# A change to a kernel

A Trainium2 kernel in raw Bass for eight cores. Each change is traced through the code before it is run; then its result is given, and at the end why.

## The inputs

From the reference program:

~~~python
kernel_name = 'mk_prb_d1_jaxref_2048_7d9f79'
def setup_inputs(seed: int = 0):
    np.random.seed(seed)
    _w = jnp.asarray
    def _L0_attn_setup():
        import jax, jax.numpy as jnp
        import numpy as np
        C = 8.0
        B, S, D = (4, 4096, 2048)
        key = jax.random.key(seed)
        k1, k2, k3, k4 = jax.random.split(key, 4)
        x = jax.random.normal(k1, (B, S, D), dtype=jnp.float32)
        std = 1.0 / np.sqrt(D)
        Wa = jax.random.normal(k2, (D, D), dtype=jnp.float32) * std
        Wx = jax.random.normal(k3, (D, D), dtype=jnp.float32) * std
        ba = jnp.zeros((D,), dtype=jnp.float32)
        bx = jnp.zeros((D,), dtype=jnp.float32)
        u = jax.random.uniform(k4, (D,), minval=0.9, maxval=0.999, dtype=jnp.float32)
        Lam = -jnp.log(u ** (-1.0 / C) - 1.0)
        return {'x': x, 'Wa': Wa, 'Wx': Wx, 'ba': ba, 'bx': bx, 'Lam': Lam}
    _L0_attn_in = _L0_attn_setup()
    def _L0_ffn_setup():
        import jax, jax.numpy as jnp
        import numpy as np
        RANK = 64
        SCALING = 1.0 / RANK
        TEMPERATURE = 1.0
        key = jax.random.key(seed)
        k_x, k_a, k_b, k_w = jax.random.split(key, 4)
        B_, S, D = (4, 2048, 2048)
        E, R, O = (8, RANK, 2048)
        x = jax.random.normal(k_x, (B_, S, D), dtype=jnp.float32)
        A = jax.random.normal(k_a, (E, R, D), dtype=jnp.float32) * (1.0 / np.sqrt(D))
        Bw = jax.random.normal(k_b, (E, O, R), dtype=jnp.float32) * 0.02
        Wr = jax.random.normal(k_w, (E, D), dtype=jnp.float32) * (1.0 / np.sqrt(D))
        br = jnp.zeros((E,), dtype=jnp.float32)
        return {'x': x, 'A': A, 'B': Bw, 'Wr': Wr, 'br': br}
    _L0_ffn_in = _L0_ffn_setup()
    _d = {
        "L0_attn_x": _L0_attn_in["x"],
        "L0_attn_Wa": _L0_attn_in["Wa"],
        "L0_attn_Wx": _L0_attn_in["Wx"],
        "L0_attn_ba": _L0_attn_in["ba"],
        "L0_attn_bx": _L0_attn_in["bx"],
        "L0_attn_Lam": _L0_attn_in["Lam"],
        "L0_ffn_A": _L0_ffn_in["A"],
        "L0_ffn_B": _L0_ffn_in["B"],
        "L0_ffn_Wr": _L0_ffn_in["Wr"],
        "L0_ffn_br": _L0_ffn_in["br"],
    }
    _x0 = _d["L0_attn_x"]
    _d["L0_attn_x"] = jax.random.normal(jax.random.fold_in(jax.random.key(seed), 1), (8, 2048, 2048), dtype=_x0.dtype)
    del _x0
    return _d
~~~

## The kernel

This version passes the check below. Parts that the changes do not touch are left out, as marked.

~~~python
import numpy as np
from contextlib import ExitStack
import concourse.bass as bass
import concourse.mybir as mybir
from concourse.bass_utils import run_bass_kernel_spmd
F32 = mybir.dt.float32
BF16 = mybir.dt.bfloat16
F16 = mybir.dt.float16
AF = mybir.ActivationFunctionType
ALU = mybir.AluOpType
AX = mybir.AxisListType.X
S = 2048
D = 2048
ER = 512
EPS = 1e-5
XS = 128.0
NC = 2
NR = 5
LA = 4
# ... lines 20 to 27 left out
class Queue:
# ... lines 29 to 32 left out
    def need(self, toks):
        for t in toks:
# ... lines 35 to 40 left out
            if self.met.get(id(sem), 0) < v:
                self.met[id(sem)] = v
                self.items.append(("wait", sem.h, v))
    def op(self, name, *args, after=(), inc=True, **kw):
        self.need(after)
        if inc:
            tok = self.sem.bump(1)
            self.items.append(("op", name, args, kw, self.sem.h, 1))
            return tok
        self.items.append(("op", name, args, kw, None, 0))
        return None
    def dma(self, out, in_, sem, after=()):
        self.need(after)
        tok = sem.bump(16)
        self.items.append(("dma", out, in_, sem.h))
        return tok
# ... lines 57 to 61 left out
            "stt": lambda: e.scalar_tensor_tensor,
            "scan": lambda: e.tensor_tensor_scan,
            "copy": lambda: e.tensor_copy, "memset": lambda: e.memset,
# ... lines 65 to 79 left out
def build_nc():
    nc = bass.Bass("TRN2", target_bir_lowering=False)
    def din(name, shape, dt=F32):
        return nc.dram_tensor(name, shape, dt, kind="ExternalInput").ap()
# ... lines 84 to 92 left out
    brb_d = din("brb", [128, 32])
    id_d = din("ident", [128, 128])
    on_d = din("ones", [128, 128])
    sel_d = din("selr", [128, 8])
    out = nc.dram_tensor("out", [D, S], F32, kind="ExternalOutput").ap()
    ad = nc.dram_tensor("ad", [16, 128, 1024], BF16, kind="Internal").ap()
    xnd = nc.dram_tensor("xnd", [D, 1024], F32, kind="Internal").ap()
    hgd = nc.dram_tensor("hgd", [2, 4, 128, 2048], BF16, kind="Internal").ap()
    top = ExitStack()
    def newsem(name):
        return Sem(top.enter_context(nc.semaphore(name)))
    def sb(name, shape, dt=F32):
        return top.enter_context(nc.sbuf_tensor(name, shape, dt))
    ident = sb("identf", [128, 128])
    ones = sb("onesf", [128, 128])
    selr = sb("selrf", [128, 8])
    brb = sb("brbf", [128, 32])
    ba = sb("ba_s", [128, 16])
    bx = sb("bx_s", [128, 16])
    lam = sb("lam_s", [128, 16])
    cng = sb("cng", [128, 16])
    epsb = sb("epsb", [128, 1])
    wrhl = sb("wrhl", [128, 512], BF16)
    car = sb("car", [128, 16])
    st6 = sb("st6", [128, 24])
    mv = [sb(f"mv{c}", [128, 16]) for c in range(NC)]
    sd = sb("sd", [128, 8])
# ... lines 120 to 137 stand in the diff
    btb = sb("btb", [128, 2048], BF16)
    wf = [sb(f"wf{j}", [128, 1024]) for j in range(6)]
    ch = [sb(f"ch{j}", [128, 512]) for j in range(19)]
    aux = [sb(f"aux{j}", [128, 512]) for j in range(2)]
    bank = [top.enter_context(nc.psum_tensor(f"pb{j}", [128, 512], F32))
            for j in range(8)]
    PE = Queue(newsem("q_pe"))
    ACT = Queue(newsem("q_act"))
    DVE = Queue(newsem("q_dve"))
    POOL = Queue(newsem("q_pool"))
    SP = Queue(newsem("q_sp"))
    def xc(j, kt, lo=False):
        t = xl[j] if lo else xh[j]
        return t[:, kt * 512:kt * 512 + 512]
    def ks(kt):
        return slice(kt * 128, kt * 128 + 128)
    def tcols(c, tb):
        return slice(c * 1024 + tb * 512, c * 1024 + tb * 512 + 512)
# ... lines 156 to 161 stand in the diff
    s_ar = [newsem(f"s_ar{j}") for j in range(16)]
    s_ad = [newsem(f"s_ad{j}") for j in range(16)]
    s_nd = [newsem(f"s_nd{j}") for j in range(2)]
    s_out = [newsem(f"s_out{j}") for j in range(4)]
    s_rg = [newsem(f"s_rg{j}") for j in range(NR)]
    s_aux = [newsem(f"s_aux{j}") for j in range(2)]
    s_stg = [newsem(f"s_stg{j}") for j in range(2)]
    x_ok = [[None] * 8 for _ in range(7)]
    x_free = [None] * 7
    row_free = [[None] * 8 for _ in range(7)]
    hg_ok = {}
    wf_free = [[] for _ in range(6)]
    ring_free = [[] for _ in range(NR)]
    ch_free = [[] for _ in range(19)]
# ... lines 176 to 199 stand in the diff
        if j == 0:
            w.append(st_hist.get("aggr"))
        t = DVE.op("bn_stats", st6[:, 6 * j:6 * j + 6], buf, after=w)
        if j == 3:
            st_hist["aggr"] = DVE.op("bn_aggr", mv[c][:, 2 * i:2 * i + 2],
                                     st6[:], after=[t])
            st_hist[(c, i)] = st_hist["aggr"]
# ... lines 207 to 213 stand in the diff
        for i in range(4):
            k = 8 * tb + 2 * i
            DVE.op("tensor_scalar", BCM[:, ks(i)], ident[:], mv[c][:, k:k + 1],
                   None, ALU.mult, after=w)
            r = DVE.op("tensor_scalar", BCR[:, ks(i)], ident[:], rs[:, i:i + 1],
                       XS, ALU.mult, ALU.mult, after=[r])
        st_hist["dg"] = r
        return r
    def bcast(dg):
# ... lines 223 to 229 left out
        bank_free[4], bank_free[5] = [m], [r]
        return [m, r]
    wh = [half(wf[j // 2], j % 2) for j in range(12)]
    XB = wh[:8]
    xb_free = {j: [] for j in range(8)}
    xb_idle = list(range(8))
    def xb_next():
        b = xb_idle.pop(0)
        return b, XB[b]
# ... lines 239 to 249 stand in the diff
    tmp_ok = [None] * 8
# ... lines 251 to 284 stand in the diff
    tr_done = {}
    def xn_tile(tb, i, hf):
        t = (xh if i < 2 else xl)[XN[tb][hf]]
# ... lines 288 to 306 stand in the diff
                   rsx[:, i:i + 1], ALU.mult, ALU.mult, after=[r])
# ... lines 308 to 331 stand in the diff
        b, B12 = xb_next()
        t = ACT.op("activation", B12, bank[0][:], AF.Copy, after=[p1, xb_free[b]])
        bank_free[0] = [t]
        f1, f2 = combos(kt, B12, t, bank[2][:], p2)
        xb_give(b, f1)
        bank_free[2] = f2
    nd_ok = {}
    x1_ld, x2_ld = {}, {}
    def xn_load(tb, kt):
        b, v = xb_next()
        ld = SP.dma(v, xnd[ks(kt), tb * 512:tb * 512 + 512], s_wh[b],
                    after=[xb_free[b], nd_ok[tb, kt]])
        return b, v, ld
# ... lines 345 to 351 stand in the diff
        (b1, B12, l1), (b2, B22, l2) = x2_ld[kt]
        f1, f2 = combos(kt, B12, l1, B22, l2)
        xb_give(b1, f1)
        xb_give(b2, f2)
    KORD = [k for i in range(8) for k in (i, i + 8)]
    HB = (4, 5, 6, 7)
    RB = 3
    AST = (0, 1, 2)
    rg = [half(r[:].bitcast(F32), j) for r in ring for j in range(2)]
    btf = btb[:].bitcast(F32)
    AR = [x.bitcast(BF16) for x in
          rg[0:4] + wh[8:12] + [half(btf, 0), half(btf, 1)] + rg[4:10]]
    a_ld, a_ok, a_done, ad_ok = {}, {}, {}, {}
    ar_free = [[] for _ in range(16)]
    def a_load(n):
        f = AST[n % 3]
        kt = KORD[n]
# ... lines 369 to 378 stand in the diff
    def a_again(n):
        a_ok[n] = [SP.dma(AR[n], ad[n], s_ar[n], after=[ad_ok[n], ar_free[n]])]
    h_mov = []
    h_done = {}
    def h_step(c, tb, n):
        kt = KORD[n]
        if n == 0:
            h_mov.clear()
        hi, lo = half(AR[n], 0), half(AR[n], 1)
# ... lines 388 to 395 left out
        for e in range(4):
            for i, (w, m) in enumerate(((hi, mh), (hi, ml), (lo, mh))):
                p = PE.op("matmul", bank[HB[e]][:], w[:, ks(e)], m,
# ... lines 399 to 402 left out
                          inc=(i == 2 and (e == 3 or n == 15)))
# ... lines 404 to 406 left out
        ar_free[n] = [p] + ([ad_ok[n]] if c == 0 else [])
        if n % 4 == 3:
            for i in range(2):
                for g in range(4):
                    k, m0, m1 = h_mov[n - 3 + g]
                    r = PE.op("matmul", bank[RB][32 * g:32 * g + 32, :],
                              wrhl[:, k * 32:k * 32 + 32], m1 if i else m0,
# ... lines 414 to 502 stand in the diff
        y = u % 2 == 1
        ITEMS.append((u, "P6"))
        ITEMS += [(u, "H0")] if y else []
        ITEMS.append((u, "P5"))
        ITEMS += [(u, "H1")] if y else []
        ITEMS.append((u, "P7"))
        ITEMS += [(u, "H2")] if y else []
# ... lines 510 to 515 left out
    NP = len(ITEMS)
# ... lines 517 to 522 left out
    def gate_phase(c, background):
        slot_n[0] = 0
        roles = {0: {"A11": 4, "A12": 5, "A21": 0, "A22": 1, "S1": 2, "S2": 3}}
# ... lines 526 to 529 left out
        ld, made, idle, split_tok, slot, prod, post = {}, {}, {}, {}, {}, {}, {}
# ... lines 531 to 537 left out
        def combine(q):
            if q >= NP:
                return
            u, name = ITEMS[q]
            r = roles[u]
            if name == "P6":
                t = DVE.op("tensor_tensor", wf[r["S1"]][:], wf[r["A21"]][:],
                           wf[r["A22"]][:], ALU.add,
                           after=[ld[u, "A21"], ld[u, "A22"],
                                  idle.get((u, "S1")), wf_free[r["S1"]]])
                made[u, "S1"] = t
                made[u, "S2"] = DVE.op("tensor_tensor", wf[r["S2"]][:],
                                       wf[r["S1"]][:], wf[r["A11"]][:],
                                       ALU.subtract,
                                       after=[t, ld[u, "A11"],
                                              idle.get((u, "S2")),
                                              wf_free[r["S2"]]])
                wf_free[r["S1"]] = wf_free[r["S2"]] = []
            if name == "P7":
                made[u, "S3"] = DVE.op("tensor_tensor", wf[r["A21"]][:],
                                       wf[r["A11"]][:], wf[r["A21"]][:],
                                       ALU.subtract, after=[made[u, "S1"]])
            if name == "P3":
                made[u, "S4"] = DVE.op("tensor_tensor", wf[r["A12"]][:],
# ... lines 562 to 572 stand in the diff
            if name[0] == "H":
                kb = int(name[1])
                hg_ld[u, kb] = SP.dma(ring[s][:], hgd[c, kb], s_rg[s],
# ... lines 576 to 591 stand in the diff
                if name == "P4":
                    for x in range(6):
                        wf_free[x] = [h, p, made[u, "S4"]] + split_tok[u, "P3"]
                return
            if name == "P5":
                load(n, "A11", [h, p])
            if name == "P7":
                load(n, "A12", [made[u, "S3"], made[u, "S2"], split_tok[u, "P1"]])
                load(n, "A21", [h, p])
            if name == "P3":
                load(n, "A22", [made[u, "S4"], split_tok[u, "P6"]])
# ... lines 603 to 608 stand in the diff
            hi, lo = ring[s][:, 0:1024], ring[s][:, 1024:2048]
            if name[0] == "H":
                kb = int(name[1])
                for o in range(2):
                    bh = btb[:, o * 1024 + kb * 128:o * 1024 + kb * 128 + 128]
                    bl = btb[:, o * 1024 + 512 + kb * 128:
                             o * 1024 + 512 + kb * 128 + 128]
                    for tb in range(2):
                        b = YBK[2 * o + tb]
                        mh, ml = half(hi, tb), half(lo, tb)
                        for i, (wt, m) in enumerate(((bh, mh), (bh, ml), (bl, mh))):
                            p = PE.op("matmul", bank[b][:], wt, m,
# ... lines 621 to 625 left out
                                      inc=(i == 2 and (kb == 3 or (o == 1 and tb == 1))))
# ... lines 627 to 674 left out
        a_t, s_t, sx_t, i_t, r_t, h_t, u_t, y_ok, bt_ok = (
            {}, {}, {}, {}, {}, {}, {}, {}, {})
# ... lines 677 to 746 left out
        def after_product(q):
# ... lines 748 to 756 left out
            if not isx:
# ... lines 758 to 780 left out
                elif name == "P3":
                    t = add_out(u, "P3", S2B, AB[1])
                    a_t[1] = sig(AB[1], ch[AB[1]][:], ba, h1, t)
                elif name == "P4":
                    t = sig(AB[2], bank[u % 2][:], ba, h2, prod[u, "P4"])
                    bank_free[u % 2] = [t]
                    a_t[2] = t
                    for blk, ht in ((0, h1), (3, h2), (1, h1), (2, h2)):
# ... lines 789 to 795 stand in the diff
                i_add = add_out(u, "P2", S1B, IB[0])
                for blk in range(4):
                    s_t[blk] = ACT.op("activation", ch[SB[blk]][:],
                                      ch[AB[blk]][:], AF.Square,
                                      after=[a_t[blk], ch_free[SB[blk]]])
                    ch_free[SB[blk]] = []
                i_t[0] = i_add
            elif name == "P6":
                for blk in range(4):
# ... lines 805 to 808 left out
                    s_t[blk] = ACT.op("activation", ch[SB[blk]][:],
                                      ch[SB[blk]][:], AF.Sqrt, scale=-1.0,
                                      bias=1.0, after=[s_t[blk]])
# ... lines 812 to 842 left out
                    stores()
                    scan(hp, 3)
                    finish(hp, 3)
                    stores()
        done = [0]
# ... lines 848 to 921 stand in the diff
                load(0, "A22", None)
            h_step(c, 1, n)
            if n == 8:
# ... lines 925 to 964 stand in the diff
    loaded = []
    aux_at = [0, 0]
    bc = {"tb": 0, "stage": 0, "tok": None, "last": []}
    def later_tokens(t, wa):
        while loaded and loaded[0][2] <= t - 2:
            task, b, _, ld = loaded.pop(0)
            if task[0] == "st":
# ... lines 972 to 985 left out
        tb = bc["tb"]
# ... lines 987 to 995 left out
        for b in range(2):
# ... lines 997 to 999 left out
            if bc["stage"] == 2 and norms[tb]:
                _, kt = norms[tb].pop(0)
                ld = SP.dma(aux[b][:], xT[ks(kt), tcols(1, tb)], s_aux[b],
                            after=[aux_free[b]])
                loaded.append((("nm", tb, kt), b, t, ld))
            elif todo:
# ... lines 1006 to 1008 left out
                ld = SP.dma(aux[b][:], xin[row:row + 128,
                                           (n % 4) * 512:(n % 4) * 512 + 512],
                            s_aux[b], after=[aux_free[b]])
                loaded.append((task, b, t, ld))
    tails = {}
    bgt = [0]
# ... lines 1015 to 1021 stand in the diff
            if name == "P7":
                for j in range(8):
                    xb_free[j] = list(wf_free[j // 2])
                for n in range(8):
# ... lines 1026 to 1031 stand in the diff
                for n in (4, 5, 6, 7):
                    ar_free[n] = list(wf_free[4 + (n - 4) // 2])
# ... lines 1034 to 1056 stand in the diff
        for q in range(NP):
            step(q)
    for p in range(6):
# ... lines 1060 to 1083 stand in the diff
    for i in range(2):
        SP.need([(s_stg[i], s_stg[i].n)])
    for i in range(16):
        POOL.need([(s_ad[i], s_ad[i].n)])
    for i in range(2):
        POOL.need([(s_nd[i], s_nd[i].n)])
# ... lines 1090 to 1116 left out
    lam = np.asarray(inputs["L0_attn_Lam"], f32)
# ... lines 1118 to 1123 left out
    selr = np.zeros((128, 8), f32)
# ... lines 1125 to 1136 left out
        "brb": np.ascontiguousarray(np.tile(br.reshape(1, 8), (128, 4))),
# ... lines 1138 to 1152 left out
~~~

## The check

Each version is built for the chip and then run in the instruction-level simulator with its race detector on. The run must end, and the outputs must be finite and agree with the reference within bounds. A version can fail by a data race, a semaphore race, a deadlock, NaN or inf, wrong values, a read of memory that it has not written, or a refusal by the build. The simulator fills memory that was never written with NaN and refuses most reads of bytes that still belong to an earlier tile.

## Change 1, to the kernel above

~~~diff
--- before.py
+++ after.py
@@ -120,18 +120,18 @@
     rs = sb("rs", [128, 8])
     rsx = sb("rsx", [128, 8])
     nbx = sb("nbx", [128, 8])
-    g_lt = sb("g_lt", [128, 32])
-    g_ls = sb("g_ls", [128, 32])
-    g_ex = sb("g_ex", [128, 32])
-    g_pr = sb("g_pr", [128, 32])
-    g_pm = sb("g_pm", [128, 32])
-    g_c1 = sb("g_c1", [128, 32])
-    g_c2 = sb("g_c2", [128, 32])
-    g_g = sb("g_g", [128, 32])
-    g_mx = sb("g_mx", [128, 4])
-    g_sm = sb("g_sm", [128, 4])
-    g_rc = sb("g_rc", [128, 4])
-    g_tm = sb("g_tm", [128, 4])
+    g_lt = sb("g_lt", [128, 64])
+    g_ls = sb("g_ls", [128, 64])
+    g_ex = sb("g_ex", [128, 64])
+    g_pr = sb("g_pr", [128, 64])
+    g_pm = sb("g_pm", [128, 64])
+    g_c1 = sb("g_c1", [128, 64])
+    g_c2 = sb("g_c2", [128, 64])
+    g_g = sb("g_g", [128, 64])
+    g_mx = sb("g_mx", [128, 8])
+    g_sm = sb("g_sm", [128, 8])
+    g_rc = sb("g_rc", [128, 8])
+    g_tm = sb("g_tm", [128, 8])
     xh = [sb(f"xh{j}", [128, 4096], F16) for j in range(7)]
     xl = [sb(f"xl{j}", [128, 4096], F16) for j in range(7)]
     ring = [sb(f"ring{j}", [128, 2048], BF16) for j in range(NR)]
@@ -156,6 +156,7 @@
     def half(t, j):
         return t[:, j * 512:j * 512 + 512]
     s_cst = newsem("s_cst")
+    s_id = newsem("s_id")
     s_wf = [newsem(f"s_wf{j}") for j in range(6)]
     s_wh = [newsem(f"s_wh{j}") for j in range(12)]
     s_ch = [newsem(f"s_ch{j}") for j in range(18)]
@@ -176,24 +177,30 @@
     aux_free = [[], []]
     bank_free = [[] for _ in range(8)]
     btb_free = []
-    for t, d in ((ident, id_d), (ones, on_d), (selr, sel_d), (brb, brb_d),
+    id_ok = SP.dma(ident[:], id_d, s_id)
+    eps_ok = DVE.op("memset", epsb[:], EPS)
+    z = DVE.op("memset", wrhl[:], 0.0)
+    sq0 = ACT.op("activation", sd[:, 0:1], epsb[:], AF.Sqrt, after=[eps_ok])
+    for t, d in ((ones, on_d), (selr, sel_d), (brb, brb_d),
                  (ba, ba_d), (bx, bx_d), (lam, lam_d)):
         cst = ACT.dma(t[:], d, s_cst)
     wrf = ch[17]
     wr_ld = ACT.dma(wrf[:, 0:128], wr_d, s_ch[17])
-    eps_ok = DVE.op("memset", epsb[:], EPS)
-    e1 = ACT.op("activation", cng[:], lam[:], AF.Exp, scale=-1.0, after=[cst])
-    e2 = ACT.op("activation", lam[:], cng[:], AF.Ln, bias=1.0, after=[e1])
-    cng_ok = ACT.op("activation", cng[:], lam[:], AF.Copy, scale=-8.0, after=[e2])
-    z = DVE.op("memset", wrhl[:], 0.0)
     def wr_view(o):
         return bass.AP(wrhl, o, [[512, 128], [32, 16], [1, 8]])
-    wr_src = bass.AP(wrf, 0, [[512, 128], [8, 16], [1, 8]])
-    wr1 = ACT.op("activation", wr_view(0), wr_src, AF.Copy, after=[wr_ld, z])
-    wr_ok = DVE.op("tensor_tensor", wr_view(8), wr_src, wr_view(0),
-                   ALU.subtract, after=[wr_ld, wr1])
-    ch_free[17] = [wr_ok]
-    sq0 = ACT.op("activation", sd[:, 0:1], epsb[:], AF.Sqrt, after=[eps_ok])
+    late = {}
+    def router_weights():
+        src = bass.AP(wrf, 0, [[512, 128], [8, 16], [1, 8]])
+        t = ACT.op("activation", wr_view(0), src, AF.Copy, after=[wr_ld, z])
+        p = DVE.op("tensor_tensor", wr_view(8), src, wr_view(0), ALU.subtract,
+                   after=[wr_ld, t])
+        ch_free[17] = [p]
+        late["wr"] = [t, p]
+    def decay_rates():
+        t = ACT.op("activation", cng[:], lam[:], AF.Exp, scale=-1.0, after=[cst])
+        t = ACT.op("activation", lam[:], cng[:], AF.Ln, bias=1.0, after=[t])
+        late["cng"] = ACT.op("activation", cng[:], lam[:], AF.Copy, scale=-8.0,
+                             after=[t])
     st_hist = {}
     def stat_sum(c, i, j, buf, ld):
         w = [ld]
@@ -207,7 +214,7 @@
         return t
     BCM, BCR = ch[7], ch[18]
     def bcast_diag(c, tb, free):
-        w = [st_hist[(c, 4 * tb + 3)], st_hist.get("dg"), cst, free]
+        w = [st_hist[(c, 4 * tb + 3)], st_hist.get("dg"), id_ok, free]
         var = bass.AP(mv[c], 8 * tb + 1, [[16, 128], [2, 4]])
         t = ACT.op("activation", sd[:, 0:4], var, AF.Sqrt, bias=epsb[:], after=w)
         r = DVE.op("reciprocal", rs[:, 0:4], sd[:, 0:4], after=[t])
@@ -239,11 +246,12 @@
     def xb_give(b, toks):
         xb_free[b] = list(toks)
         xb_idle.append(b)
-    def split(src, ready, j, kt):
-        w = [ready, x_free[j], row_free[j][kt]]
-        t = ACT.op("activation", xc(j, kt), src, AF.Copy, after=w)
+    def cast(src, ready, j, kt):
+        return ACT.op("activation", xc(j, kt), src, AF.Copy,
+                      after=[ready, x_free[j], row_free[j][kt]])
+    def residue(src, t, j, kt):
         p = DVE.op("tensor_tensor", xc(j, kt, True), src, xc(j, kt),
-                   ALU.subtract, after=w + [t])
+                   ALU.subtract, after=[t, x_free[j], row_free[j][kt]])
         x_ok[j][kt] = [t, p]
         return [t, p]
     TMP = (3, 4, 5, 6, 7, 8, 9, 10)
@@ -251,34 +259,44 @@
     chx = [t[:].bitcast(F16) for t in ch]
     def tmp_view(kt, lo):
         return half(chx[TMP[kt]], 1 if lo else 0)
+    owed = []
+    def pay():
+        while owed:
+            owed.pop(0)()
     def combos(kt, B12, n1, B22, n2):
         w = [n1, ch_free[TMP[kt]]]
-        t = ACT.op("activation", tmp_view(kt, False), B12, AF.Copy, after=w)
-        d12 = DVE.op("tensor_tensor", tmp_view(kt, True), B12,
-                     tmp_view(kt, False), ALU.subtract, after=w + [t])
-        tmp_ok[kt] = [t, d12]
-        s22 = split(B22, n2, 6, kt)
+        c12 = ACT.op("activation", tmp_view(kt, False), B12, AF.Copy, after=w)
+        c22 = cast(B22, n2, 6, kt)
         b3, T1 = xb_next()
         q = DVE.op("tensor_tensor", T1, B12, xc(0, kt), ALU.subtract,
                    after=[n1, xb_free[b3], x_ok[0][kt]])
         q = DVE.op("tensor_tensor", T1, T1, xc(0, kt, True), ALU.subtract, after=[q])
+        pay()
+        cT1 = cast(T1, q, 5, kt)
+        d12 = DVE.op("tensor_tensor", tmp_view(kt, True), B12,
+                     tmp_view(kt, False), ALU.subtract, after=w + [c12])
+        tmp_ok[kt] = [c12, d12]
+        s22 = residue(B22, c22, 6, kt)
         b4, T3 = xb_next()
         q3 = DVE.op("tensor_tensor", T3, B22, B12, ALU.subtract,
                     after=[n1, n2, xb_free[b4]])
-        sT1 = split(T1, q, 5, kt)
+        cT3 = cast(T3, q3, 2, kt)
         b5, T2 = xb_next()
         q2 = DVE.op("tensor_tensor", T2, B22, T1, ALU.subtract,
                     after=[n2, q, xb_free[b5]])
-        xb_give(b4, split(T3, q3, 2, kt))
-        xb_give(b3, sT1 + [q2])
+        cT2 = cast(T2, q2, 1, kt)
+        xb_give(b3, residue(T1, cT1, 5, kt) + [q2])
+        xb_give(b4, residue(T3, cT3, 2, kt))
         b6, X3 = xb_next()
         q4 = DVE.op("tensor_tensor", X3, xc(4, kt), T2, ALU.subtract,
                     after=[q2, xb_free[b6], x_ok[4][kt]])
         q5 = DVE.op("tensor_tensor", X3, X3, xc(4, kt, True), ALU.add, after=[q4])
-        xb_give(b5, split(T2, q2, 1, kt) + [q4])
-        xb_give(b6, split(X3, q5, 3, kt))
-        return [t, d12, q3], s22 + [q2, q3]
+        cX3 = cast(X3, q5, 3, kt)
+        xb_give(b5, residue(T2, cT2, 1, kt) + [q4])
+        owed.append(lambda: xb_give(b6, residue(X3, cX3, 3, kt)))
+        return [c12, d12, q3], s22 + [q2, q3]
     XN = {0: (2, 5), 1: (1, 3)}
+    LF = (0, 1, 2, 3, 4, 5, 0, 1, 2, 3, 0, 1, 2, 3, 0, 1)
     land_free = [[] for _ in range(6)]
     land = {}
     xn_ok = {}
@@ -288,19 +306,21 @@
         return bass.AP(t, 0, [[4096, 128], [1, 4096]]).bitcast(F32).rearrange(
             "p (k c) -> p k c", k=8)[:, :, (i % 2) * 128:(i % 2) * 128 + 128]
     def land_load(p):
-        f = p % 6
+        f = LF[p]
         row = (p // 2) * 128
         land[p] = SP.dma(wf[f][:], xin[row:row + 128,
                                        (p % 2) * 1024:(p % 2) * 1024 + 1024],
                          s_wf[f], after=[land_free[f]])
-    def norm_tile(i):
+    def tile_sums(i):
         for j in range(4):
             p = 2 * i + j // 2
-            a = stat_sum(0, i, j, half(wf[p % 6], j % 2), land[p])
-        a = st_hist[(0, i)]
-        t = ACT.op("activation", sd[:, i:i + 1], mv[0][:, 2 * i + 1:2 * i + 2],
-                   AF.Sqrt, bias=epsb[:], after=[a, sq0])
-        r = DVE.op("reciprocal", rs[:, i:i + 1], sd[:, i:i + 1], after=[t])
+            stat_sum(0, i, j, half(wf[LF[p]], j % 2), land[p])
+        late["sd", i] = ACT.op("activation", sd[:, i:i + 1],
+                               mv[0][:, 2 * i + 1:2 * i + 2], AF.Sqrt,
+                               bias=epsb[:], after=[st_hist[(0, i)], sq0])
+    def norm_tile(i):
+        r = DVE.op("reciprocal", rs[:, i:i + 1], sd[:, i:i + 1],
+                   after=[late["sd", i]])
         r = DVE.op("tensor_scalar", rsx[:, i:i + 1], rs[:, i:i + 1], XS, None,
                    ALU.mult, after=[r])
         r = DVE.op("stt", nbx[:, i:i + 1], mv[0][:, 2 * i:2 * i + 1], -1.0,
@@ -308,24 +328,29 @@
         for h in range(2):
             p = 2 * i + h
             t = ACT.op("activation", xn_tile(i // 4, i % 4, h),
-                       wf[p % 6][:].rearrange("p (k c) -> p k c", k=8),
+                       wf[LF[p]][:].rearrange("p (k c) -> p k c", k=8),
                        AF.Identity, scale=rsx[:, i:i + 1], bias=nbx[:, i:i + 1],
                        after=[r])
-            land_free[p % 6] = [t]
-        xn_ok[i // 4, i % 4] = t
+            land_free[LF[p]] = [t]
+            xn_ok[i // 4, i % 4, h] = t
     def transposed(tb, kt, b):
         for i in range(4):
             p = PE.op("matmul", bank[b][:, ks(i)],
                       xn_tile(tb, i, kt // 8)[:, kt % 8, :], ident[:],
                       start=True, stop=True, skip_group_check=True,
-                      after=[cst, xn_ok[tb, i], bank_free[b]], inc=(i == 3))
+                      after=[id_ok, xn_ok[tb, i, kt // 8], bank_free[b]], inc=(i == 3))
         row_free[XN[tb][kt // 8]][kt % 8] = p
         return p
+    first_cast = {}
     def x_first0(n):
         kt = KORD[n]
         b = n % 3
         p = transposed(0, kt, b)
-        bank_free[b] = split(bank[b][:], p, 0 if kt < 8 else 4, kt % 8)
+        first_cast[n] = cast(bank[b][:], p, 0 if kt < 8 else 4, kt % 8)
+    def x_first0_lo(n):
+        kt = KORD[n]
+        bank_free[n % 3] = residue(bank[n % 3][:], first_cast[n],
+                                   0 if kt < 8 else 4, kt % 8)
     def x_second0(kt):
         p1 = transposed(1, kt, 0)
         p2 = transposed(1, kt + 8, 2)
@@ -345,7 +370,11 @@
     def x_first1(n):
         kt = KORD[n]
         b, v, ld = x1_ld[n]
-        xb_give(b, split(v, ld, 0 if kt < 8 else 4, kt % 8))
+        first_cast[n] = cast(v, ld, 0 if kt < 8 else 4, kt % 8)
+    def x_first1_lo(n):
+        kt = KORD[n]
+        b, v, ld = x1_ld[n]
+        xb_give(b, residue(v, first_cast[n], 0 if kt < 8 else 4, kt % 8))
     def x_second1_load(kt):
         x2_ld[kt] = (xn_load(1, kt), xn_load(1, kt + 8))
     def x_second1(kt):
@@ -369,10 +398,13 @@
         a_ld[n] = SP.dma(ch[f][:], apk[ks(kt), :], s_ch[f], after=[ch_free[f]])
     def a_row(n):
         f = AST[n % 3]
-        hi, lo = half(AR[n], 0), half(AR[n], 1)
-        w = [a_ld[n], ar_free[n]]
-        t = ACT.op("activation", hi, ch[f][:], AF.Copy, after=w)
-        p = DVE.op("tensor_tensor", lo, ch[f][:], hi, ALU.subtract, after=w + [t])
+        first_cast["a", n] = ACT.op("activation", half(AR[n], 0), ch[f][:],
+                                    AF.Copy, after=[a_ld[n], ar_free[n]])
+    def a_row_lo(n):
+        f = AST[n % 3]
+        t = first_cast["a", n]
+        p = DVE.op("tensor_tensor", half(AR[n], 1), ch[f][:], half(AR[n], 0),
+                   ALU.subtract, after=[a_ld[n], ar_free[n], t])
         ch_free[f] = [t, p]
         a_ok[n] = [t, p]
         ad_ok[n] = POOL.dma(ad[n], AR[n], s_ad[n], after=[t, p])
@@ -414,89 +446,100 @@
                               start=(n == 3 and i == 0),
                               stop=(n == 15 and i == 1),
                               skip_group_check=True, tile_position=(0, 32 * g),
-                              after=[wr1, wr_ok,
+                              after=[late["wr"],
                                      bank_free[RB] if n == 3 else None],
                               inc=(i == 1 and g == 3))
             h_done[4] = r
-    def h_out(buf, free):
+    def h_out(blocks, lgb):
         ok = []
         for e in range(4):
+            b = blocks[e]
+            w = [h_done[e], ch_free[b]]
             if e % 2 == 0:
-                t = ACT.op("activation", buf["H"][e], bank[HB[e]][:], AF.Copy,
-                           after=[h_done[e], free["H"][e]])
+                t = ACT.op("activation", ch[b][:], bank[HB[e]][:], AF.Copy, after=w)
             else:
-                t = DVE.op("copy", buf["H"][e], bank[HB[e]][:],
-                           after=[h_done[e], free["H"][e]])
+                t = DVE.op("copy", ch[b][:], bank[HB[e]][:], after=w)
             bank_free[HB[e]] = [t]
             ok.append(t)
-        lg = ACT.op("activation", buf["LG"], bank[RB][:], AF.Copy,
-                    after=[h_done[4], free["LG"]])
+        lg = ACT.op("activation", ch[lgb][:], bank[RB][:], AF.Copy,
+                    after=[h_done[4], ch_free[lgb]])
         bank_free[RB] = [lg]
         return lg, ok
-    def g4(t):
-        return bass.AP(t, 0, [[32, 128], [8, 4], [1, 8]])
-    def g4b(t):
-        return bass.AP(t, 0, [[4, 128], [1, 4], [0, 8]])
-    def g4s(t, o):
-        return bass.AP(t, o, [[32, 128], [8, 4]])
-    def logits_t(buf, lg, gb):
-        for j in range(4):
-            p = PE.op("matmul", bank[gb][:, j * 8:j * 8 + 8], buf["LG"][:, ks(j)],
+    def g8(t):
+        return bass.AP(t, 0, [[64, 128], [8, 8], [1, 8]])
+    def g8b(t):
+        return bass.AP(t, 0, [[8, 128], [1, 8], [0, 8]])
+    def g8s(t, o):
+        return bass.AP(t, o, [[64, 128], [8, 8]])
+    def logits_t(lgs):
+        for j in range(8):
+            lg, b = lgs[j // 4]
+            p = PE.op("matmul", bank[4][:, j * 8:j * 8 + 8], ch[b][:, ks(j % 4)],
                       selr[:], start=True, stop=True, skip_group_check=True,
-                      after=[lg, cst, bank_free[gb]], inc=(j == 3))
+                      after=[lg, cst, bank_free[4]], inc=(j == 7))
         return p
-    def gates(p, gb):
-        t = DVE.op("stt", g_lt[:], bank[gb][:, 0:32], 1.0 / XS, brb[:], ALU.mult,
-                   ALU.add, after=[p, cst])
-        bank_free[gb] = [t]
-        m = DVE.op("reduce_max", g_mx[:], g4(g_lt), axis=AX, after=[t])
-        t = DVE.op("tensor_tensor", g4(g_ls), g4(g_lt), g4b(g_mx), ALU.subtract,
+    def gates(p):
+        for h in range(2):
+            t = DVE.op("stt", g_lt[:, 32 * h:32 * h + 32],
+                       bank[4][:, 32 * h:32 * h + 32], 1.0 / XS, brb[:],
+                       ALU.mult, ALU.add, after=[p, cst])
+        bank_free[4] = [t]
+        m = DVE.op("reduce_max", g_mx[:], g8(g_lt), axis=AX, after=[t])
+        t = DVE.op("tensor_tensor", g8(g_ls), g8(g_lt), g8b(g_mx), ALU.subtract,
                    after=[m])
-        t = ACT.op("activation", g_ex[:], g_ls[:], AF.Exp, after=[t])
-        t = DVE.op("reduce_sum", g_sm[:], g4(g_ex), axis=AX, after=[t])
+        x = ACT.op("activation", g_ex[:], g_ls[:], AF.Exp, after=[t])
+        q0 = DVE.op("memset", g_pm[:], -1.0)
+        return [x, q0]
+    def gates_end(w):
+        x, q0 = w
+        t = DVE.op("reduce_sum", g_sm[:], g8(g_ex), axis=AX, after=[x])
         t = DVE.op("reciprocal", g_rc[:], g_sm[:], after=[t])
-        t = DVE.op("tensor_tensor", g4(g_pr), g4(g_ex), g4b(g_rc), ALU.mult,
+        t = DVE.op("tensor_tensor", g8(g_pr), g8(g_ex), g8b(g_rc), ALU.mult,
                    after=[t])
-        q = DVE.op("memset", g_pm[:], -1.0)
+        q = q0
         for e in range(7):
-            q = DVE.op("tensor_max", g4s(g_pm, e + 1), g4s(g_pm, e),
-                       g4s(g_pr, e), after=[t, q])
-        m = DVE.op("tensor_max", g_tm[:], g4s(g_pm, 7), g4s(g_pr, 7), after=[q])
+            q = DVE.op("tensor_max", g8s(g_pm, e + 1), g8s(g_pm, e),
+                       g8s(g_pr, e), after=[t, q])
+        m = DVE.op("tensor_max", g_tm[:], g8s(g_pm, 7), g8s(g_pr, 7), after=[q])
         a = DVE.op("tensor_tensor", g_c1[:], g_pr[:], g_pm[:], ALU.is_gt, after=[q])
-        b = DVE.op("tensor_tensor", g4(g_c2), g4(g_pr), g4b(g_tm), ALU.is_ge,
+        b = DVE.op("tensor_tensor", g8(g_c2), g8(g_pr), g8b(g_tm), ALU.is_ge,
                    after=[m])
         t = DVE.op("tensor_tensor", g_c1[:], g_c1[:], g_c2[:], ALU.mult,
                    after=[a, b])
         return DVE.op("stt", g_g[:], g_pr[:], 1.0 / (64.0 * XS), g_c1[:],
                       ALU.mult, ALU.mult, after=[t])
-    def gate_rows(e, ok, buf, free, gb):
-        gv = bass.AP(g_g, 2 * e, [[32, 128], [8, 4], [1, 2], [0, 64]])
-        gx = buf["GX"]
+    GXB = (18, 10)
+    gx_free = [None, None]
+    def gate_rows(tb, e, ok, b):
+        gv = bass.AP(g_g, 32 * tb + 2 * e, [[64, 128], [8, 4], [1, 2], [0, 64]])
+        x = GXB[tb]
+        gx = ch[x][:]
         t = DVE.op("copy", gx.rearrange("p (j e r) -> p j e r", j=4, e=2), gv,
-                   after=[ok, free["GX"]])
+                   after=[ok, gx_free[tb], ch_free[x]])
         for j in range(4):
-            p = PE.op("matmul", bank[gb][:, ks(j)], gx[:, ks(j)], ident[:],
+            p = PE.op("matmul", bank[b][:, ks(j)], gx[:, ks(j)], ident[:],
                       start=True, stop=True, skip_group_check=True,
-                      after=[t, cst, bank_free[gb]], inc=(j == 3))
-        free["GX"] = [p]
+                      after=[t, id_ok, bank_free[b]], inc=(j == 3))
+        gx_free[tb] = p
         return p
-    def gated(c, tb, e, buf, free, h_ok, p, gb):
-        i = e % 2
-        hf = buf["H"][e]
-        t = DVE.op("tensor_tensor", hf, hf, bank[gb][:], ALU.mult,
-                   after=[h_ok[e], p])
-        bank_free[gb] = [t]
-        sg = buf["SG"][i]
+    def gated(c, tb, e, blk, h_ok, p, b):
+        i = tb
+        hf = ch[blk][:]
+        t = DVE.op("tensor_tensor", hf, hf, bank[b][:], ALU.mult,
+                   after=[h_ok, p])
+        bank_free[b] = [t]
+        sg = aux[i][:].bitcast(BF16)
         hi, lo = half(sg, 0), half(sg, 1)
-        h = ACT.op("activation", hi, hf, AF.Copy, after=[t, free["SG"][i]])
-        q = DVE.op("tensor_tensor", lo, hf, hi, ALU.subtract,
-                    after=[t, h, free["SG"][i]])
-        o = hgd[c, e].rearrange("p (w t n) -> p w t n", w=2, t=2)[:, :, tb, :]
-        s = ACT.dma(o, sg.rearrange("p (w n) -> p w n", w=2), s_stg[i],
-                    after=[h, q])
-        free["SG"][i] = [s]
-        hg_ok[c, e, tb] = s
-        return [h, q, s]
+        h = ACT.op("activation", hi, hf, AF.Copy, after=[t, aux_free[i]])
+        def end():
+            q = DVE.op("tensor_tensor", lo, hf, hi, ALU.subtract, after=[t, h])
+            o = hgd[c, e].rearrange("p (w t n) -> p w t n", w=2, t=2)[:, :, tb, :]
+            s = SP.dma(o, sg.rearrange("p (w n) -> p w n", w=2), s_stg[i],
+                       after=[h, q])
+            aux_free[i] = [s]
+            hg_ok[c, e, tb] = s
+            ch_free[blk] = [h, q]
+        return end
     UNITS = 16
     ITEMS = [(0, "P1"), (0, "P2")]
     for u in range(UNITS):
@@ -562,11 +605,13 @@
                                        wf[r["A12"]][:], wf[r["S2"]][:],
                                        ALU.subtract,
                                        after=[made[u, "S2"], split_tok[u, "P2"]])
-        def prep(q):
+        SRC = {"P1": ("A11", "A11"), "P2": ("A12", "A12"), "P6": ("S2", "S2"),
+               "P5": ("S1", "S1"), "P7": ("A21", "S3"), "P3": ("A12", "S4"),
+               "P4": ("A22", "A22")}
+        def weights(q):
             if q >= NP:
                 return
             u, name = ITEMS[q]
-            r = roles[u]
             s = slot_n[0] % NR
             slot_n[0] += 1
             slot[q] = s
@@ -576,16 +621,20 @@
                                       after=[ring_free[s], hg_ok[c, kb, 0],
                                              hg_ok[c, kb, 1]])
                 return
-            src, ok = {"P1": ("A11", "A11"), "P2": ("A12", "A12"),
-                       "P6": ("S2", "S2"), "P5": ("S1", "S1"),
-                       "P7": ("A21", "S3"), "P3": ("A12", "S4"),
-                       "P4": ("A22", "A22")}[name]
+            src, ok = SRC[name]
             tok = ld[u, ok] if ok[0] == "A" else made[u, ok]
+            hi = ring[s][:, 0:1024]
+            split_tok[u, name] = [ACT.op("activation", hi, wf[roles[u][src]][:],
+                                         AF.Copy, after=[tok, ring_free[s]])]
+        def weights_lo(q):
+            if q >= NP or ITEMS[q][1][0] == "H":
+                return
+            u, name = ITEMS[q]
+            s = slot[q]
             hi, lo = ring[s][:, 0:1024], ring[s][:, 1024:2048]
-            w = [tok, ring_free[s]]
-            h = ACT.op("activation", hi, wf[r[src]][:], AF.Copy, after=w)
-            p = DVE.op("tensor_tensor", lo, wf[r[src]][:], hi, ALU.subtract,
-                        after=w + [h])
+            h = split_tok[u, name][0]
+            p = DVE.op("tensor_tensor", lo, wf[roles[u][SRC[name][0]]][:], hi,
+                       ALU.subtract, after=[h, ring_free[s]])
             split_tok[u, name] = [h, p]
             n = u + 1
             if n >= UNITS:
@@ -603,6 +652,9 @@
                 idle[n, "S1"] = [h, p]
             if name == "P4":
                 idle[n, "S2"] = [h, p]
+        def prep(q):
+            weights(q)
+            weights_lo(q)
         def product(q):
             u, name = ITEMS[q]
             s = slot[q]
@@ -789,7 +841,7 @@
                         a_t[blk] = ACT.op("activation", ch[AB[blk]][:],
                                           ch[AB[blk]][:], AF.Exp,
                                           scale=cng[:, ht:ht + 1],
-                                          after=[a_t[blk], cng_ok])
+                                          after=[a_t[blk], late["cng"]])
                     bt_split(hp, 1)
                 return
             if name == "P2":
@@ -848,74 +900,74 @@
         def step(q):
             combine(q + LA + 1)
             product(q)
-            prep(q + LA)
+            weights(q + LA)
             after_product(q)
+            weights_lo(q + LA)
             background(q)
             done[0] = q + 1
         def begin():
             load(0, "A11", None)
             load(0, "A12", None)
         return begin, prep, product, after_product, load, combine, step
-    def half_b(ap):
-        return ap.bitcast(BF16)
-    def g_bufs(blocks, f):
-        w = [ch[j][:] for j in blocks]
-        b = {"LG": w[0], "H": w[1:5], "GX": w[5], "SG": [half_b(w[6]), half_b(w[7])]}
-        fr = {"LG": f[0], "H": f[1:5], "GX": f[5], "SG": [f[6], f[7]]}
-        return b, fr
-    GB1 = (11, 12, 13, 14, 15, 16, 17, 2)
-    GB2 = (6, 7, 8, 9, 10, 11, 12, 18)
+    HT = ((11, 12, 15, 16), (6, 7, 8, 9))
+    LT = (14, 17)
     def x_and_h(c, gp):
         begin, prep, product, after_product, load, combine, step = gp
         for n in range(16):
             if c == 0:
+                if 1 <= n < 5:
+                    norm_tile(3 + n)
+                if n < 3:
+                    land_load(10 + 2 * n)
+                    land_load(11 + 2 * n)
                 if n < 4:
-                    for p in (10 + 2 * n, 11 + 2 * n):
-                        if p < 16:
-                            land_load(p)
-                if n + 4 < 16:
-                    a_load(n + 4) if n + 4 >= 3 else None
-                if n < 4:
-                    norm_tile(4 + n)
-                if n == 1:
-                    for k in (4, 5, 6, 7):
-                        ar_free[k] = list(land_free[4 + (k - 4) // 2])
-                if n == 3:
+                    tile_sums(4 + n)
+                if n + 3 < 16:
+                    x_first0(n + 3)
+                    a_row(n + 3)
+                if n + 2 < 16:
+                    x_first0_lo(n + 2)
+                    a_row_lo(n + 2)
+                if n + 5 < 16:
+                    a_load(n + 5)
+                if n == 2:
+                    router_weights()
+                if n == 4:
                     for j in range(8):
                         xb_free[j] = list(land_free[j // 2])
-                if n + 2 < 16:
-                    x_first0(n + 2)
-                if n + 2 < 16:
-                    a_row(n + 2)
-                if n == 10:
-                    x_second0(0)
-                if n == 13:
-                    x_second0(1)
+                    decay_rates()
+                if n in (7, 10, 13):
+                    x_second0((n - 7) // 3)
             else:
-                if n + 10 < 16:
-                    x1_ld[n + 10] = xn_load(0, KORD[n + 10])
+                if n + 11 < 16:
+                    x1_ld[n + 11] = xn_load(0, KORD[n + 11])
+                if n + 7 < 16:
+                    x_first1(n + 7)
                 if n + 6 < 16:
-                    x_first1(n + 6)
-                if n + 6 < 16:
+                    x_first1_lo(n + 6)
                     a_again(n + 6)
+                if n in (6, 9, 12):
+                    x_second1_load((n - 6) // 3)
                 if n in (8, 11, 14):
-                    x_second1_load((n - 8) // 3)
-                if n in (10, 13):
-                    x_second1((n - 10) // 3)
+                    x_second1((n - 8) // 3)
             h_step(c, 0, n)
-        buf, free = g_bufs(GB1, [list(ch_free[j]) for j in GB1])
-        lg, hok = h_out(buf, free)
-        gts = None
+        lgs, hoks = [], []
+        lg, hok = h_out(HT[0], LT[0])
+        lgs.append((lg, LT[0]))
+        hoks.append(hok)
+        if c == 1:
+            x_second1_load(3)
         for n in range(16):
             kt = n // 2
-            if n % 2 == 0 and kt + 2 < 8:
+            if n % 2 == 0 and kt + 3 < 8:
                 if c == 0:
-                    x_second0(kt + 2)
+                    x_second0(kt + 3)
                 else:
-                    x_second1(kt + 2)
-                    if kt + 3 < 8:
-                        x_second1_load(kt + 3)
-            if n == 12:
+                    x_second1(kt + 3)
+                    if kt + 4 < 8:
+                        x_second1_load(kt + 4)
+            if n == 10:
+                pay()
                 for w in range(4):
                     wf_free[w] = xb_free[2 * w] + xb_free[2 * w + 1]
                 load(0, "A21", None)
@@ -925,40 +977,48 @@
                 wf_free[4] = ar_free[4] + ar_free[5]
                 wf_free[5] = ar_free[6] + ar_free[7]
                 begin()
-            if n == 3:
-                gts = gates(logits_t(buf, lg, 1), 1)
-            if n in (5, 7, 9, 11):
-                e = (n - 5) // 2
-                last = gated(c, 0, e, buf, free, hok,
-                             gate_rows(e, gts, buf, free, 1), 1)
             if n in (11, 13):
                 s = (n - 11) // 2
                 ring_free[s] = ar_free[2 * s] + ar_free[2 * s + 1]
                 prep(s)
+            if n == 13:
+                combine(2)
         for s in (2, 3, 4):
             ring_free[s] = ar_free[6 + 2 * s] + ar_free[7 + 2 * s]
         btb_free[:] = ar_free[8] + ar_free[9]
-        al = last + free["SG"][0] + free["SG"][1] + free["GX"] + [gts]
-        for j in GB1:
-            ch_free[j] = list(al)
         hd = [h_done[e] for e in range(5)]
         for b in TMP:
             ch_free[b] = ch_free[b] + hd
-    def tail_gates(c):
-        buf, free = g_bufs(GB2, [list(ch_free[j]) for j in GB2])
-        lg, hok = h_out(buf, free)
+        lg, hok = h_out(HT[1], LT[1])
+        lgs.append((lg, LT[1]))
+        hoks.append(hok)
+        return lgs, hoks
+    def all_gates(c, lgs, hoks):
         st = {}
+        ROWS = {2: 0, 3: 1, 4: 2, 5: 3}
         def run(q):
             if q == 0:
-                st["g"] = gates(logits_t(buf, lg, 4), 4)
-            elif q in (1, 2, 3, 4):
-                e = q - 1
-                last = gated(c, 1, e, buf, free, hok,
-                             gate_rows(e, st["g"], buf, free, 4), 4)
-                if e == 3:
-                    al = last + free["SG"][0] + free["SG"][1] + free["GX"]
-                    for j in GB2:
-                        ch_free[j] = list(al)
+                st["p"] = logits_t(lgs)
+            if q == 1:
+                st["w"] = gates(st["p"])
+            if q == 2:
+                st["g"] = gates_end(st["w"])
+                for b in LT:
+                    ch_free[b] = [st["p"]]
+            if q - 1 in ROWS:
+                e = ROWS[q - 1]
+                ends = [gated(c, tb, e, HT[tb][e], hoks[tb][e], st["r", tb],
+                              4 + 2 * (e % 2) + tb) for tb in range(2)]
+            if q in ROWS:
+                e = ROWS[q]
+                for tb in range(2):
+                    st["r", tb] = gate_rows(tb, e, st["g"], 4 + 2 * (e % 2) + tb)
+            if q - 1 in ROWS:
+                for f in ends:
+                    f()
+                if q == 6:
+                    for i in range(2):
+                        ch_free[GXB[i]] = [gx_free[i]]
         return run
     todo = [("st", n) for n in range(32)]
     norms = {tb: [(tb, kt) for kt in KORD] for tb in range(2)}
@@ -1015,7 +1075,7 @@
     def bg0(q):
         tails[0](q)
         u, name = ITEMS[q]
-        if q >= 6 and not (bc["tb"] == 2):
+        if q >= 7 and not (bc["tb"] == 2):
             later_tokens(bgt[0], u % 2 == 0 and name != "P1")
             bgt[0] += 1
         if u == UNITS - 1:
@@ -1026,6 +1086,7 @@
                     x1_ld[n] = xn_load(0, KORD[n])
             if name == "H2":
                 x_first1(0)
+                x_first1(1)
             if name == "H3":
                 for s in (0, 1):
                     ar_free[2 * s] = ar_free[2 * s + 1] = list(ring_free[s])
@@ -1034,23 +1095,28 @@
                 ar_free[8] = ar_free[9] = list(btb_free)
                 for n in range(4):
                     a_again(n)
-                x_first1(1)
+                x_first1_lo(0)
+                x_first1(2)
+                x_first1(3)
             if name == "P3":
-                for n in (2, 3, 4):
-                    x_first1(n)
-                for n in (8, 9):
+                for n in (1, 2, 3):
+                    x_first1_lo(n)
+                x_first1(4)
+                x_first1(5)
+                for n in (8, 9, 10):
                     x1_ld[n] = xn_load(0, KORD[n])
                 for n in (4, 5):
                     a_again(n)
             if name == "P4":
-                x_first1(5)
+                x_first1_lo(4)
+                x_first1_lo(5)
+                x_first1(6)
                 for s in (2, 3, 4):
                     ar_free[6 + 2 * s] = ar_free[7 + 2 * s] = list(ring_free[s])
     def bg1(q):
         tails[1](q)
     def go_on(gp):
         begin, prep, product, after_product, load, combine, step = gp
-        combine(2)
         for q in range(2, LA):
             combine(q + 1)
             prep(q)
@@ -1060,24 +1126,34 @@
         land_load(p)
     for n in range(3):
         a_load(n)
+    tile_sums(0)
     for i in range(4):
+        if i < 3:
+            tile_sums(i + 1)
         norm_tile(i)
         for p in (6 + 2 * i, 7 + 2 * i):
             if p < 10:
                 land_load(p)
     a_row(0)
     x_first0(0)
-    a_load(3)
     x_first0(1)
     a_row(1)
+    a_row_lo(0)
+    x_first0_lo(0)
+    x_first0_lo(1)
+    a_row_lo(1)
+    a_load(3)
+    a_load(4)
+    x_first0(2)
+    a_row(2)
     gp0 = gate_phase(0, bg0)
-    x_and_h(0, gp0)
-    tails[0] = tail_gates(0)
+    hl = x_and_h(0, gp0)
+    tails[0] = all_gates(0, *hl)
     go_on(gp0)
     xb_idle.sort()
     gp1 = gate_phase(1, bg1)
-    x_and_h(1, gp1)
-    tails[1] = tail_gates(1)
+    hl = x_and_h(1, gp1)
+    tails[1] = all_gates(1, *hl)
     go_on(gp1)
     for b in range(4):
         SP.need([(s_out[b], s_out[b].n)])
~~~

### Trace

1. The diff, hunk by hunk.
   - Router tiles `g_*` double in width (32 to 64, 4 to 8).
   - `s_id` is new. `ident` loads on SP under it; the other constants stay on ACT under `s_cst`.
   - Router weights and decay rates move into `router_weights` and `decay_rates`.
   - `bcast_diag` waits `id_ok`, not `cst`.
   - `split` becomes `cast` plus `residue`. `combos` is reordered, and its last residue goes into `owed`.
   - Landing slots follow `LF`; `norm_tile` loses its sums to `tile_sums`; `xn_ok` is kept per half.
   - `x_first0`, `x_first1` and `a_row` gain `_lo` halves.
   - `h_out`, `logits_t`, `gates`, `gate_rows` and `gated` use ch blocks, banks 4 to 7 and `aux`. The store moves to SP.
   - `prep` splits into `weights` and `weights_lo`, and `step` interleaves them.
   - `x_and_h` has new distances; `all_gates` replaces `tail_gates`; bg0, `go_on` and the prologue follow.

2. Space. x tiles 114688, ring 20480, btb 4096, wf 24576, ch 38912 and aux 4096 give 206848 bytes. The small tiles are ident and ones 1024, selr 32, brb 128, four 64-byte tiles 256, epsb 4, wrhl 1024, car 64, st6 96, mv 128, sd/rs/rsx/nbx 128, and g tiles 8*256+4*32=2176. They sum to 5060. The total is 211908, or 211936 with epsb padded to 32. The Trainium skill (SBUF) gives 224 KiB less 16 KiB, about 208 KiB. About 1 KiB remains, so it fits.

3. Constants. Who orders `ones`, now that `bcast_diag` drops `cst`? `logits_t` makes PE wait `cst` at background step 0, and `bcast` starts only at `q >= 7`. ACT waits `cst` in `decay_rates` at n=4, before `ba` is read in the gate phase. DVE waits `cst` in `gates`. `late["wr"]` is set at n=2 and first read in `h_step` n=3. `late["cng"]` is set at n=4.

4. Landing. Pieces 0..5 go to slots 0..5, 6..9 to 0..3, 10..13 to 0..3, and 14, 15 to 0, 1. Piece 6 loads after `norm_tile(0)` and piece 8 after `norm_tile(1)`. At n=0 pieces 10, 11 reuse slots 0, 1, freed by `norm_tile(3)`. At n=1 `norm_tile(4)` precedes 12, 13; at n=2 `norm_tile(5)` precedes 14, 15. `norm_tile(7)` at n=4 precedes the `xb_free` assignment.

5. The removed lines set `ar_free[4..7]` from slots 4, 5. Does `a_row(4)` at n=1 overwrite wf[4] while it is being read? The ACT read in `norm_tile(2)` waited the DVE sums. PE waited `xn_ok` of tile 3, later on ACT, and the ACT cast in `x_first0(0)` waited PE. `a_row(4)` follows that cast on ACT, and its DVE half waits its own cast. The ordering survives the removal.

6. Banks 0 to 2. `x_first0(n+3)` needs `bank_free` from `x_first0_lo(n)`, issued at trip n-2 or in the prologue. At n=0, `x_first0(3)` uses bank 0 after `x_first0_lo(0)`. At n=7 the highest residue issued is 9 (bank 0), and 8 (bank 2) is earlier; piece 10 holds only bank 1. So `x_second0(0)` gets clean banks. At n=10 pieces 12 and 11 are finished; at n=13 pieces 15 and 14 are. `combos` frees bank 2 with residue, `q2` and `q3`.

7. A rows. `a_load(n+5)` shares its slot with n+2, whose `a_row_lo` is issued just before. Prologue loads 3 and 4 follow residues 0 and 1.

8. Does `xb_idle.pop(0)` ever find an empty list in core pass 1? Eight are loaded at P7, leaving idle 0. H3 gives one: idle 1. P3 gives three and loads three: idle 1. P4 gives two: idle 3. Trips 0 to 4 load one and give one: 3. n=5 gives 4, n=6 gives 5, and the pair load leaves 3. n=8 has 5; `combos` takes b3, b4, b5 down to 2 and ends at 6 once both sources return. n=9 is 7, then 5. n=11 and n=14 each start from 5 and, with `pay`, end at 7. Each later pair repeats 7 to 5. The last `combos` is kt=7 at n=8, and `pay` at n=10 settles the debt before wf 0..3 are taken.

9. `owed` delays `x_ok[3]`. Only later products can need it, and `pay` has run by n=10. Its lo write still waits `row_free[3][kt]`.

10. `x_first1(1)` moves to H2 and writes xh[4]. With the role assignment of P2 (A12 times the second half), xh[4] would belong to P2, issued before unit 15's P6. The `product` lines that set `x_free` are left out.

11. Weights. `ring_free` of slot (q+4)%5 comes from product q-1, before both halves. `split_tok` is a one-entry list until `weights_lo`; `combine` runs before `weights`, so it sees complete lists. `p` waits h, and h waited the load. `combine(2)` at n=13 follows A21 and A22 loads at n=10 and `begin` at n=8.

12. Gates. Logits go to bank 4 in columns 0..63. Two `stt` calls read one PSUM and one SBUF tensor. `g8` spans 8 groups of 8, and gate_rows offset 32*tb+2e stays inside 64. Rows for e use banks 4,5 or 6,7 alternately; `gated` for e runs at the next q and waits `p`. `gx` waits the previous PE token. aux[i] waits `aux_free[i]`, renewed by `end()` before the next `gated`. `g_pm` memset precedes the chain that waits `q0`. Stores for e=0 exist at q=3, while the first H item sits in unit 1, about q=10, so its load is issued about step 6.

13. ch blocks. `HT`, `LT` and `GXB` hold 6..12 and 14..18 into the first steps, leaving 0..5 and 13. Bcast blocks 7 and 18 are released at q=6, and later tokens now start at 7. Whether unit 0 outputs touch 14 to 17 earlier rests on omitted tables `AB`, `S1B` and `S2B`; nothing printed shows a clash.

14. Deadlock. Every wait names a token made earlier in emission, the new SP store included, so no cycle over the queues can form. `s_stg` has one store in flight per semaphore.

15. No printed line yields a fault. The riskiest new access is the long hold of the ch blocks under `all_gates`; it closes by `ch_free[blk] = [h, q]` only if unit 0 avoids them. Next is the write into wf[4] without `ar_free`, closed by the PE wait on `xn_ok`. The forecast is a pass; a race over a ch block would be the likeliest failure.

Verdict before the run: it passes the check (chance of passing: 77 in 100).

### Result

The version passed the check. It also gave the right result on a Trainium2 chip.

## Why change 1 passed

A near version failed with a data race:

~~~text
PsumBankConflict: PSUM bank conflict (core 0): Activation READ(pb0) and the earlier PE WRITE(pb0) both use PSUM bank 0, partitions 0-31, and nothing orders them: the earlier instruction is PE instruction #124 and engine Activation is only synchronized with PE instructions through #120.
Prior Instruction I-1316 :  PE Matmult out=[dt.float32@pb0_set+384:[[512, 128], [1, 128]]] in=[dt.float32@identf_set:[[128, 128], [1, 128]], dt.float32@xl1_set+128:[[2048, 128], [1, 128]]] start_tensor_calc=True stop_tensor_calc=True tile_size=(128, 128) tile_position=(0, 0)  update:S[q_pe]++1
[cut]
~~~

From that version to this one:

~~~diff
--- before.py
+++ after.py
@@ -937,6 +937,6 @@
                         xb_free[j] = list(land_free[j // 2])
                     decay_rates()
-                if n in (6, 10, 14):
-                    x_second0((n - 6) // 4)
+                if n in (7, 10, 13):
+                    x_second0((n - 7) // 3)
             else:
                 if n + 11 < 16:
~~~

The change splits the old `split` into `cast` and `residue`; in the loop `x_first0` issues the cast of a piece and `x_first0_lo` its residue one trip later. `bank_free[n % 3]` is renewed only in the `_lo` half, so between the two a held bank carries a stale token. The risk is `x_second0`, which writes banks 0 and 2.

Here it runs under `if n in (7, 10, 13):`. At n=7 `x_first0_lo(9)` has just renewed bank 0 and the residue of piece 8 renewed bank 2; only piece 10, in bank 1, is open. At n=10 piece 13 is open, again bank 1; at n=13 none is.

The near version had `if n in (6, 10, 14):`. At n=6 piece 9 has been cast from bank 0, but `bank_free[0]` still names piece 6. The message fits by count: ten transposes (40 matmuls), h steps 0 to 5 (72) and the router group (8) make 120, the point through which Activation is synchronized. Matmuls 121 to 124 are `transposed(1, 0, 0)`, whose last one writes `pb0_set+384`. Matmuls 117 to 120 are the transposes of piece 9, and its cast is the Activation read of bank 0 that waits only for those, so it is the reader in the message. The rule that two engines must be ordered on one bank and quadrant comes from the message and the Trainium skill (PSUM).

The trace in hindsight. The forecast was right. Step 6 decided it: it placed pieces 8, 9 and 10 in banks 2, 0 and 1 at n=7, and the recount agrees.

Step 13 is false in "Bcast blocks 7 and 18 are released at q=6": block 7 is `HT[1][1]`, whose `end()` runs at q=4; only 18 comes at q=6.

Steps 10, 12 and 13 rested partly on left-out lines: the `x_free` assignments, the item order, and the tables `AB`, `S1B` and `S2B`. The run settles, for the simulator, the doubts about xh[4] and the ch blocks; the right result was also had on a chip. Step 15 ranked the ch blocks above the bank hold that broke the near version.

To carry over. When a cast and its residue on a PSUM bank are split across loop trips and only the second renews the bank's free token, list the bank still open at each trip where another producer writes fixed banks.
